# A change to a kernel

A Trainium2 kernel in raw Bass. Each change is traced through the code before it is run; then its result is given, and at the end why.

## The inputs

From the reference program:

~~~python
kernel_name = 'mk_seq_postln_d1_jaxref_r4_d14bf5'
~~~

The reference program's inputs, by name, type and shape:

~~~text
L0_attn_x: float32 [2, 4096, 256]
L0_attn_Wq: float32 [256, 256]
L0_attn_bq: float32 [256]
L0_attn_Wk: float32 [256, 256]
L0_attn_bk: float32 [256]
L0_attn_Wv: float32 [256, 256]
L0_attn_bv: float32 [256]
L0_attn_Wo: float32 [256, 256]
L0_attn_bo: float32 [256]
L0_ffn_W_r: float32 [256, 256]
L0_ffn_W_k: float32 [256, 256]
L0_ffn_W_v: float32 [256, 256]
L0_ffn_mu_r: float32 [256]
L0_ffn_mu_k: float32 [256]
~~~

## The kernel

This version passes the check below. Parts that the changes do not touch are left out, as marked.

~~~python
from contextlib import ExitStack
import concourse.bass as bass
from concourse import mybir
F32 = mybir.dt.float32
BF16 = mybir.dt.bfloat16
F16 = mybir.dt.float16
I32 = mybir.dt.int32
ALU = mybir.AluOpType
ACT = mybir.ActivationFunctionType
NB, L, D, H, DH = 2, 4096, 256, 16, 16
NT = L // 128
U = max(1, min(512, int(0.6 * 512)))
SCALE = 0.25
EPS = 1e-5
A_COLS = (U + 15) // 16
# ... lines 16 to 22 stand in the diff
PVLAG = 6
class Engine:
    def __init__(self, sem):
        self.sem, self.n, self.q, self.seen = sem, 0, [], {}
    def waits(self, toks):
        for t in toks:
            if t is None:
                continue
            s, v = t
            if self.seen.get(id(s), 0) < v:
                self.seen[id(s)] = v
                self.q.append(("w", s, v))
    def do(self, f, *toks):
        self.waits(toks)
        self.n += 1
        self.q.append(("i", f, self.sem, 1))
        return (self.sem, self.n)
    def quiet(self, f, *toks):
        self.waits(toks)
        self.q.append(("i", f, None, 0))
    def run(self, e):
        for item in self.q:
            if item[0] == "w":
                e.wait_ge(item[1], item[2])
            else:
                r = item[1](e)
                if item[2] is not None:
                    r.then_inc(item[2], item[3])
class Line:
    def __init__(self, sem):
        self.sem, self.n = sem, 0
    def dma(self, eng, f, *toks):
        eng.waits(toks)
        self.n += 16
        eng.q.append(("i", f, self.sem, 16))
        return (self.sem, self.n)
    @property
    def all(self):
        return (self.sem, self.n) if self.n else None
class Ring:
    def __init__(self, slots):
        self.slots, self.free, self.i = slots, [()] * len(slots), 0
    def take(self):
        s = self.i % len(self.slots)
        self.i += 1
        return s, self.slots[s], self.free[s]
def attention_rwkv(nc, x, Wq, bq, Wk, bk, Wv, bv, Wo, bo, W_r, W_k, W_v, mu_r, mu_k, out):
    ctx = ExitStack()
    with ctx:
        def sb(name, shape, dt=F32):
            return ctx.enter_context(nc.sbuf_tensor(name, shape, dt))
        def sem(name):
            return ctx.enter_context(nc.semaphore(name))
        def line(name):
            return Line(sem(name))
        pe, act, dve, pool, sp = (Engine(sem("s_" + n)) for n in ("pe", "act", "dve", "pool", "sp"))
        QSC = nc.dram_tensor("QSC", [NB, 3, D, L], BF16, kind="Internal").ap()
        KTC = nc.dram_tensor("KTC", [NB, 3, D, L], BF16, kind="Internal").ap()
        KSC = nc.dram_tensor("KSC", [NB, 3, 2, D, L // 2], BF16, kind="Internal").ap()
        QN, AO = ([nc.dram_tensor(f"{n}{b}", [L, w], F32, kind="Internal").ap() for b in range(NB)]
                  for n, w in (("QN", H * (DH + 1)), ("AO", D)))
        IDX = nc.dram_tensor("IDX", [len(GROUPS), 8, 384], I32, kind="Internal").ap()
# ... lines 85 to 92 left out
        AB = [sb(f"AB{i}", [128, 1024]) for i in range(3)]
        JK = [sb(f"JK{i}", [128, 1024], BF16) for i in range(2)]
        E = [sb(f"E{i}", [128, U]) for i in range(NE)]
        EH = [E[i][:].bitcast(BF16).rearrange("p (u w) -> p u w", w=2)[:, :, 1] for i in range(NE)]
        W2 = {n: sb("W_" + n, [128, 2, D]) for n in ("k", "o", "rT", "kT", "vT")}
        WH = {n: (sb(f"W{n}h", [128, 2, D], F16), sb(f"W{n}l", [128, 2, D], F16)) for n in ("k", "q", "v")}
# ... lines 99 to 103 left out
        bvb = sb("bvb", [128, D])
        bob = sb("bob", [128, D])
        zero = sb("zero", [128, D])
# ... lines 107 to 116 left out
        OB = SCR[:, 0:2048].bitcast(F16).rearrange("p (a n) -> p a n", a=16)
        OA = SCR[:, 2048:4608].bitcast(F16).rearrange("p (a n) -> p a n", a=A_COLS)
# ... lines 119 to 121 left out
        EL = [SCR[:, 6936 + 154 * i:7090 + 154 * i].bitcast(F16)[:, 0:U] for i in range(NE)]
# ... lines 123 to 125 left out
        SS = [sb(f"S{g}", [128, NT, n]) for g, (_, _, n) in enumerate(GROUPS)]
        dif = sb("dif", [128, NT, 8])
        msk = sb("msk", [128, NT, 8], BF16)
        msk2 = sb("msk2", [128, NT, 8], BF16)
        msk3 = sb("msk3", [128, NT, 8], BF16)
# ... lines 131 to 143 stand in the diff
        rec = sb("rec", [128, 3])
        osum = sb("osum", [128, 3, DH])
        OG = [sb(f"OG{i}", [128, 3, DH]) for i in range(2)]
        room = [0]
        def ff_tiles(count, w=D):
# ... lines 149 to 158 stand in the diff
        CP = ctx.enter_context(nc.psum_tensor("CP", [128, 2, 512], F32))
        BP = ctx.enter_context(nc.psum_tensor("BP", [128, 512], F32))
        PV = ctx.enter_context(nc.psum_tensor("PV", [128, 512], F32))
        DP = ctx.enter_context(nc.psum_tensor("DP", [128, 2, 1024], F32))
        C = Ring([CP[:, i, :] for i in range(2)])
        B = Ring([BP[:], PV[:]])
        DR = Ring([DP[:, i, :] for i in range(2)])
        spent = [0.0]
        def charge(a, b):
            n = 1
            for w in b.shape[1:]:
                n *= w
            spent[0] += max(n, 64) * (4 if a.dtype == F32 else 1) / 2400.0
# ... lines 172 to 180 stand in the diff
                    pe.quiet(f)
# ... lines 182 to 196 stand in the diff
            s, slot, free = ring.take()
            pe.waits((free if free and isinstance(free[0], tuple) else (free or None,)) + toks)
            for n, (o, a, i) in enumerate(trs):
                spent[0] += 128 / 2400.0
# ... lines 201 to 212 left out
        pool.do(lambda e: e.affine_select(out=ident[:], in_=ident[:], compare_op=ALU.not_equal, fill=1.0, base=0,
                                          pattern=[[-1, 128]], channel_multiplier=1), t)
        t = pool.do(lambda e: e.affine_select(out=trib[:], in_=onesb[:], compare_op=ALU.is_ge, fill=0.0, base=0,
# ... lines 216 to 224 left out
        def wload(dst, src):
            return l_w.dma(sp, lambda e: e.dma_start(dst, src))
        wraw = {"k": W2["k"][:], "q": QS[1][:, 0:1024].bitcast(F32).rearrange("p (k n) -> p k n", k=2),
                "v": QS[1][:, 1024:2048].bitcast(F32).rearrange("p (k n) -> p k n", k=2)}
        for d, w in ((wraw["k"], Wk), (wraw["q"], Wq), (wraw["v"], Wv), (W2["o"][:], Wo)):
            wload(d, w.rearrange("(k p) n -> p k n", p=128))
        raw = {"rT": (AB[0], W_r), "kT": (AB[1], W_k), "vT": (AB[2], W_v)}
# ... lines 232 to 239 left out
        t_w = l_w.all
        t_wh = {}
        for n, sc in (("k", WS / 2), ("q", WS), ("v", WS)):
            w, (wh, wl) = wraw[n], WH[n]
            t = pool.do(lambda e, w=w, sc=sc: e.tensor_scalar(w, w, sc, 0.0, ALU.mult, ALU.add), t_w)
            t = pool.do(lambda e, w=w, wh=wh: e.tensor_copy(wh[:], w), t)
            t_wh[n] = pool.do(lambda e, w=w, wh=wh, wl=wl: e.tensor_tensor(wl[:], w, wh[:], ALU.subtract), t)
        pool.do(lambda e: e.tensor_scalar(cols[:, BK], cols[:, BK], WS / 2, None, ALU.mult), t_w)
        pool.do(lambda e: e.tensor_scalar(cols[:, MR1], cols[:, MR], -1.0, 1.0, ALU.mult, ALU.add))
        t_cols = pool.do(lambda e: e.tensor_scalar(cols[:, MK1], cols[:, MK], -1.0, 1.0, ALU.mult, ALU.add))
        t_ffw = None
        for n, (buf, w) in raw.items():
            src = buf[:, 0:512].rearrange("p (k c) -> p k c", k=2)
            trs = [(lambda s, i=i, j=j: s[:, (2 * i + j) * 128:(2 * i + j + 1) * 128],
                    src[:, j, 128 * i:128 * i + 128], ident[:]) for i in range(2) for j in range(2)]
            s, slot, tp = turn(C, trs, t_w, t_id)
            t_ffw = C.free[s] = act.do(lambda e, n=n, slot=slot: e.activation(
                W2[n][:].rearrange("p k c -> p (k c)"), slot, ACT.Copy, scale=0.5 if n == "vT" else 1.0), tp)
        zs = zero[:].unsqueeze(1).broadcast_to([128, NT, D])
        for b in range(NB):
            l_z.dma(sp, lambda e, b=b: e.dma_start(AO[b].rearrange("(t p) c -> p t c", p=128), zs), t_zero)
# ... lines 261 to 268 left out
        now = {"fast": True, "main": True}
        def dup(e, o, v):
            return e.tensor_scalar(o, v, 1.0, 0.0, ALU.mult, ALU.add)
        def split(src, *src_t):
# ... lines 273 to 275 left out
            old = l_s[i].all
            fast = now["fast"]
            d = dve if fast else pool
            cp = (lambda o, v, *w: act.do(lambda e: e.copy(o, v), *w)) if fast else \
                 (lambda o, v, *w: pool.do(lambda e: dup(e, o, v), *w))
            t1 = cp(hi, src, old, *src_t)
            t2 = d.do(lambda e: e.tensor_tensor(kr, src, hi, ALU.subtract), t1, t_kf[0], *src_t)
            t3 = cp(mid, kr, t2)
            t4 = d.do(lambda e: e.tensor_tensor(lo, kr, mid, ALU.subtract), t3, old)
            t_kf[0] = t4
            return i, (t1, t3, t4)
        def parts(o, n, cs, ws, moving):
            mms = []
            for j, (xa, wi) in enumerate(((XH, 0), (XL, 0), (XH, 1))):
                for k in range(2):
                    xv, wv = xa[:, k, cs], WH[n][wi][:, k, ws]
                    a, b_ = (wv, xv) if moving else (xv, wv)
                    mms.append((o, a, b_, (j, k) == (0, 0), (j, k) == (2, 1)))
            return mms
        t_qn = [None]
        def project(b):
            xb = x[b]
            def load_x(c):
                i = c % 2
                l_x[i].dma(sp, lambda e: e.dma_start(
# ... lines 301 to 303 left out
            t_qz = pool.do(lambda e: e.memset(qn[:, :, :, DH:DH + 1], 0.0), l_q[0].all, t_xin[0], *(
# ... lines 305 to 326 left out
            mms = [(lambda s, h=h: s[:, h:h + 1], W2["k"][:, k, 128 * h:128 * h + 128], xbar[:, k:k + 1], k == 0, k == 1)
# ... lines 328 to 334 left out
            for half in range(2):
# ... lines 336 to 340 left out
                for c in range(4):
                    w = (t_sh, t_kf[0], t_qn[0], t_xin[0])
                    s, slot, tp = yield from fill_slowly(B, mms_of("k", c + 4), t_xt, t_xl, t_wh["k"])
                    t1 = B.free[s] = act.do(lambda e, slot=slot, sh=sh: e.activation(
                        kt[:, 512:1024], slot, ACT.Identity, bias=sh), tp, *w)
                    yield
                    s, slot, tp = yield from fill_slowly(B, mms_of("k", c))
                    t2 = B.free[s] = dve.do(lambda e, slot=slot, sh=sh: e.tensor_scalar(
                        kt[:, 0:512], slot[:, 0:512], sh, None, ALU.add), tp, *w)
                    en = dve if now["fast"] else pool
                    t3 = en.do(lambda e: e.tensor_tensor(kf[:, 0:512], kt[:, 0:512], kt[:, 512:1024], ALU.add),
                               t1, t2, t_kf[0], t_qn[0])
                    t4 = en.do(lambda e: e.tensor_tensor(kf[:, 512:1024], kt[:, 0:512], kt[:, 512:1024], ALU.subtract))
                    yield
                    i, ts = split(kf, t3, t4)
                    for m in range(3):
                        l_s[i].dma(sp, lambda e, m=m, i=i, c=c, hs=hs: e.dma_start(
                            KSC[b, m, :, hs, c * 512:(c + 1) * 512].rearrange("m p n -> p m n"),
                            sp3[i][m].rearrange("p (m n) -> p m n", m=2)), ts[m])
                    for _ in range(5):
                        yield
                    i, ts = split(kt, t1, t2)
                    for m in range(3):
                        l_s[i].dma(sp, lambda e, m=m, i=i, c=c, hs=hs: e.dma_start(
                            KTC[b, m, hs, :].rearrange("p (m n) -> p m n", m=2)[:, :, c * 512:(c + 1) * 512],
                            sp3[i][m].rearrange("p (m n) -> p m n", m=2)), ts[m])
                    for _ in range(5):
                        yield
                for c in range(4):
                    for j in range(2):
                        s, slot, tp = yield from fill_slowly(B, mms_of("q", 2 * c + j), t_wh["q"])
                        t = B.free[s] = act.do(lambda e, slot=slot, bqc=bqc, j=j: e.activation(
# ... lines 373 to 376 left out
                    for m in range(3):
                        l_s[i].dma(sp, lambda e, m=m, i=i, c=c, hs=hs: e.dma_start(
# ... lines 379 to 381 left out
                    for j in range(2):
# ... lines 383 to 386 left out
                        tq = B.free[s] = act.do(lambda e, slot=slot, j=j: e.copy(
                            qn[:, 4 * j:4 * j + 4, :, 0:DH], slot.rearrange("p (j h d) -> p j h d", j=4, d=DH)), tp,
                            l_q[0].all, t_qz)
                        yield
                    l_q[0].dma(sp, lambda e, c=c, half=half: e.dma_start(
                        QN[b][c * 1024:(c + 1) * 1024, 136 * half:136 * half + 136].rearrange("(j p) c -> p j c", p=128),
                        qn.rearrange("p j h d -> p j (h d)")), tq)
                    for _ in range(4):
                        yield
                ready[b, half] = (l_s[0].all, l_s[1].all)
            ready["v", b] = (l_q[0].all,)
        vs_free = [None]
        t_vs = {}
        def values(b):
            for t in range(NT):
                s, slot, tp = fill(B, parts(lambda s: s[:, 0:D], "v", slice(128 * t, 128 * t + 128), slice(0, D), False),
                                   t_wh["v"])
                sv = slot[:, 0:D].rearrange("p (h d) -> p h d", d=DH)
                ta = act.do(lambda e, sv=sv, t=t: e.mul(VS[:, t, :, 0:DH], sv, 1.0 / WS), tp, vs_free[0], t_const)
                tb = dve.do(lambda e, sv=sv, t=t: e.scalar_tensor_tensor(
                    out=VS[:, t, :, DH:2 * DH], in0=sv, scalar=1.0 / WS, in1=VS[:, t, :, 0:DH],
                    op0=ALU.mult, op1=ALU.subtract), ta, vs_free[0])
                B.free[s] = (ta, tb)
# ... lines 410 to 417 left out
        def load_stack(ln, rows, w):
            for r, v in enumerate(rows):
                ln.dma(sp, lambda e, v=v: e.dma_start(*v), *w)
        def load_head(n):
# ... lines 422 to 425 left out
            load_stack(l_k[i], [(KS[i][16 * r:16 * r + 16, :, :], KSC[b, m, :, hr, :].rearrange("m p n -> p m n"))
                                for r, m in enumerate(KORD)], w)
            load_stack(l_k[i], [(QS[i][16 * r:16 * r + 16, :], QSC[b, m, hr, :]) for r, m in enumerate(QORD)], w)
        t_sp_free = [None]
        def here():
            return tuple((e.sem, e.n) for e in (pe, act, dve, pool) if e.n)
        def period(n, g, hl, t, u):
# ... lines 433 to 436 left out
            ld = l_k[i].all
            ab, jk = AB[k % 3], JK[k % 2]
            for j in range(2):
                c0 = 1024 * u + 512 * j
                s, slot, tp = fill(C, [(lambda s: s, q, KS[i][0:96, 1, c0:c0 + 512], True, True)], ld)
                ta = C.free[s] = act.do(lambda e, slot=slot, j=j, ab=ab: e.activation(
                    ab[:, 512 * j:512 * j + 512], slot, ACT.Abs), tp, t_ab[k % 3], t_ffw)
            mms = [(lambda s, j=j: s[:, 512 * j:512 * j + 512], q,
                    KS[i][0:96, 0, 1024 * u + 512 * j:1024 * u + 512 * j + 512], True, True) for j in range(2)]
            s, slot, tp = fill(DR, mms)
            t_head[i] = tp
            w = t_sp_free[0] if (t, u, hl) == (0, 0, 0) else None
            td = dve.do(lambda e, slot=slot: e.tensor_tensor_reduce(
                out=jk[:], in0=slot, in1=ab[:], scale=1.0, scalar=-3.0e38, op0=ALU.add, op1=ALU.max,
                accum_out=SPr[:, t, hl, u:u + 1]), tp, ta, t_jk[k % 2], w)
            DR.free[s] = t_ab[k % 3] = t_jk[k % 2] = td
            return td
        l_m = line("l_m")
        l_i = line("l_i")
# ... lines 456 to 463 stand in the diff
                r = m[:, t:t + 1, :].broadcast_to([128, NT - 1 - t, n])
                mms.append((lambda s, t=t: s[:, (t + 1) * n:NT * n], onesb[:], r, False, t == NT - 2))
            return fill(B, mms, tm, t_id)
        def capture(g, t_spars):
            n = GROUPS[g][2]
            sg = SS[g][:]
            t = dve.do(lambda e: e.scalar_tensor_tensor(
                out=sg, in0=SPr[:, :, 0:n, 0], scalar=0.0, in1=SPr[:, :, 0:n, 1], op0=ALU.max, op1=ALU.max),
                t_spars)
# ... lines 473 to 479 stand in the diff
            m1, m2, m3 = (m[:].rearrange("p t h -> p (t h)")[:, 0:NT * n].rearrange("p (t h) -> p t h", h=n)
                          for m in (msk, msk2, msk3))
            cd = cand[:, 0:n]
            cf = cand[:].bitcast(F32)[:, 0:n].unsqueeze(1).broadcast_to([128, NT, n])
            t = t_s
            for h in range(n):
                c0 = (h0 + h) * (DH + 1) + DH
                t_m = l_m.dma(sp, lambda e, h=h, c0=c0: e.dma_start(
                    QN[b][:, c0:c0 + 1].rearrange("(t p) o -> p t o", p=128), sg[:, :, h:h + 1]), t, *ready["v", b])
            t = dve.do(lambda e: e.memset(cd, 1 << 30))
# ... lines 490 to 540 stand in the diff
                t = dve.do(lambda e, j=j: e.tensor_scalar(OB[:, j, 0:NT * n], fb[:, 0:NT * n], float(j), None,
# ... lines 542 to 555 stand in the diff
            for h in range(n):
                mms = [(lambda s: s[0:A_COLS, 0:16], OA[:, :, n * j + h], OB[:, :, n * j + h], j == 0, j == NT - 1)
                       for j in range(NT)]
                s, slot, tp = fill(B, mms, t_a, t_b)
# ... lines 560 to 591 stand in the diff
                for h in range(ha, hb):
                    for c, (_, w) in enumerate(CH):
                        k = 3 * h + c
                        l_g.dma(pool, lambda e, k=k, w=w: e.indirect_dma_start(
                            out=QG[0:w, k, :], out_offset=None, in_=QNr[b],
                            in_offset=bass.IndirectOffsetOnAxis(ap=ixf[0:w, k:k + 1], axis=0)),
                            t, t_m, st["qst"], (pool.sem, pool.n), *ready["v", b])
                        yield "wait"
            def arrange(ha, hb):
# ... lines 601 to 603 left out
                t = pool.do(lambda e: dup(e, z[0], q), l_g.all, st["qst"])
# ... lines 605 to 612 left out
                t = pool.do(lambda e: e.tensor_scalar(mr, m, -0.5, 0.0, ALU.mult, ALU.add))
                t = pool.do(lambda e: e.tensor_copy(mz[0], mr), t)
                t = pool.do(lambda e: e.tensor_tensor(mr, mr, mz[0], ALU.subtract), t)
                t = pool.do(lambda e: e.tensor_copy(mz[1], mr), t)
# ... lines 617 to 629 stand in the diff
                while len(pend) > lim:
                    j, tile, te = pend.pop(0)
                    first, last = tile == 0, tile == 2 * 16 - 1
                    pe.quiet(lambda e, j=j, tile=tile, first=first: e.matmul(
                        PV[0:2 * DH + 1, 0:U], VS[:, tile, h, :], EH[j], start=first, stop=False),
                        te, *(st["pv"] if first else ()), *t_vs[b])
                    spent[0] += 2 * U / 2400.0
                    tp = pe.do(lambda e, j=j, tile=tile, last=last: e.matmul(
                        PV[0:2 * DH + 1, 0:U], VS[:, tile, h, :], EL[j], start=False, stop=last))
                    st["e"][j] = tp
                    st["pvt"] = tp
            def load_ka(h):
                hr = slice(16 * h, 16 * h + 16)
                load_stack(l_a, [(KA[16 * r:16 * r + 16, :], KTC[b, m, hr, :]) for r, m in enumerate(KORD)],
                           (st["ka"], t_const) + ready[b, h // 8])
            for hl in range(n):
# ... lines 646 to 650 left out
                trs = [(lambda s, a=a, w=w: s.bitcast(BF16)[:, a:a + w], QST[0:w, 3 * hl + c, :],
                        identb[0:w, 0:w]) for c, (a, w) in enumerate(CH[:2])]
                trs.append((lambda s: s.bitcast(BF16)[:, 256:256 + CH[2][1] + 1], QST[0:52, 3 * hl + 2, :],
                            identb[0:52, 0:52]))
                s, slot, tp = turn(C, trs, t_q, t_id)
                st["qst"] = tp
# ... lines 657 to 663 stand in the diff
                                            QT[i][0:99, 0:U], True, True)], t2, ld)
                    j = st["ne"] % NE
                    st["ne"] += 1
                    te = B.free[s] = act.do(lambda e, slot=slot, j=j: e.activation(
                        E[j][:], slot[:, 0:U], ACT.Exp, scale=2 * SCALE / WS), tp, st["e"][j])
                    te = (pool if now["main"] or (j % 3 == 0 and not (hs < n and hl == 0)) else dve).do(lambda e, j=j: e.tensor_tensor(
# ... lines 670 to 677 stand in the diff
                    yield
# ... lines 679 to 685 stand in the diff
                s, slot, tp = turn(B, trs, t)
                st["ot"][i] = tp
                sv = slot[:, 0:192].rearrange("p (c d) -> p c d", c=3)
                t1 = dve.do(lambda e, sv=sv: e.reciprocal(rec[:], sv[:, :, 2 * DH]), tp, st.get("rec"))
                t = dve.do(lambda e, sv=sv: e.tensor_copy(osum[:], sv[:, :, 0:DH]), st.get("rec"))
                t = dve.do(lambda e, sv=sv: e.tensor_tensor(osum[:], osum[:], sv[:, :, DH:2 * DH], ALU.add), t)
                B.free[s] = t
                t = dve.do(lambda e, i=i: e.tensor_tensor(
                    OG[i][:], osum[:], rec[:].unsqueeze(2).broadcast_to([128, 3, DH]), ALU.mult),
                    t, t1, l_o[i].all)
                st["rec"] = t
                bv3 = bvb[:, DH * h:DH * h + DH].unsqueeze(1).broadcast_to([128, 3, DH])
                t = pool.do(lambda e, i=i, bv3=bv3: e.tensor_tensor(OG[i][:], OG[i][:], bv3, ALU.add), t, t_w)
                for c, (_, w) in enumerate(CH):
# ... lines 700 to 727 stand in the diff
                if not tail:
# ... lines 729 to 735 stand in the diff
                else:
                    t = pool.do(lambda e: e.tensor_scalar(dst, src, r[:, 0:1], r[:, 1:2], ALU.mult, ALU.add), *toks)
                T["n", q] = t
                return t
            def stats(src, q, *toks):
                i = q % 2
                t = dve.do(lambda e: e.bn_stats(fst[:, i, :], src), *toks, *g(("st", i)))
                t = T["st", i] = dve.do(lambda e: e.bn_aggr(fmv[:, q, :], fst[:, i, :]), t, *g(("n", q)))
# ... lines 744 to 749 stand in the diff
            def f1(t):
                i, j = t % 3, t % 2
                s, slot, tp = turn(B, [(lambda s, k=k: s[:, 128 * k:128 * k + 128],
                                        fao[i][:, 128 * k:128 * k + 128], ident[:]) for k in range(2)], *g(("ld", t)))
                T["T0", t] = tp
                T["aT", t] = B.free[s] = act.do(lambda e: e.copy(
                    faT[j].rearrange("p k n -> p (k n)"), slot[:, 0:256]), tp, *g(("yp", t - 2)))
# ... lines 757 to 771 stand in the diff
                                        fx1[t % 4][:, 128 * k:128 * k + 128], ident[:]) for k in range(2)],
                                   *g(("x1", t)))
                T["T1", t] = tp
# ... lines 775 to 781 stand in the diff
                                fmp[m][:, k, :], x1T[i][:, k, 0:128], cols[:, cb.start + k:cb.start + k + 1]),
                                ta, t_cols, *g(("mx", t - 1)))
            def f5(t):
                i, j = t % 3, t % 2
                cur, prv = x1T[i][:, :, 1:129], x1T[i][:, :, 0:128]
                for m, (ca, cb) in enumerate(((MR, MR1), (MK, MK1))):
# ... lines 788 to 794 stand in the diff
                        else:
                            pool.do(lambda e, m=m, k=k, cb=cb: e.tensor_scalar(
                                fmp[m][:, k, :], prv[:, k, :], cols[:, cb.start + k:cb.start + k + 1], 0.0,
                                ALU.mult, ALU.add), *w, t_cols)
# ... lines 799 to 847 stand in the diff
        lanes = {"s": [], "a": [], "b": []}
        def step(lane):
            q = lanes[lane]
            while q:
                try:
                    return next(q[0]) or "work"
                except StopIteration:
                    q.pop(0)
            return None
        def until(key):
            while key not in ready:
                assert step("b")
        done = {}
        def select_job(g):
            while (1, 1) not in ready:
# ... lines 863 to 881 stand in the diff
        t_cap = {}
        lanes["b"] += [project(0)]
        until((0, 0))
        now["fast"] = False
# ... lines 886 to 888 left out
        credit = 0.0
        def background():
# ... lines 891 to 898 stand in the diff
                if n + 1 < NB * H:
                    until(((n + 1) // H, (n + 1) % H // 8))
                    load_head(n + 1)
                for t in range(NT):
                    for u in range(2):
                        td = period(n, g, hl, t, u)
                        credit = min(credit + BUDGET, 4 * BUDGET)
                        credit -= background()
# ... lines 907 to 913 stand in the diff
            ring.slots += [DP[:, m, 0:512], DP[:, m, 512:1024]]
            ring.free += [DR.free[m]] * 2
        now["main"] = False
        more = True
        while more:
# ... lines 919 to 928 stand in the diff
        ctx.enter_context(nc.allow_non_contiguous_dma(reason="columns, indices and maxima are small"))
        block = ctx.enter_context(nc.Block())
# ... lines 931 to 934 left out
        block.sync(sp.run)
_INS = ['L0_attn_x', 'L0_attn_Wq', 'L0_attn_bq', 'L0_attn_Wk', 'L0_attn_bk', 'L0_attn_Wv', 'L0_attn_bv',
        'L0_attn_Wo', 'L0_attn_bo', 'L0_ffn_W_r', 'L0_ffn_W_k', 'L0_ffn_W_v', 'L0_ffn_mu_r', 'L0_ffn_mu_k']
def kernel(**inputs):
    import numpy as np
    import concourse.bacc as bacc
    from concourse.bass_utils import run_bass_kernel_spmd as run
    nc = bacc.Bacc("TRN2", target_bir_lowering=False, num_devices=1)
    arrays, args = {}, []
    for name in _INS:
        a = np.ascontiguousarray(inputs[name])
        arrays[f"in_{name}"] = a
        args.append(nc.dram_tensor(f"in_{name}", a.shape, F32, kind="ExternalInput").ap())
    out = nc.dram_tensor("out_0", (NB, L, D), F32, kind="ExternalOutput").ap()
# ... lines 949 to 951 left out
~~~

## The check

Each version is built for the chip and then run in the instruction-level simulator with its race detector on. The run must end, and the outputs must be finite and agree with the reference within bounds. A version can fail by a data race, a semaphore race, a deadlock, NaN or inf, wrong values, a read of memory that it has not written, or a refusal by the build. The simulator fills memory that was never written with NaN and refuses most reads of bytes that still belong to an earlier tile.

## Change 1, to the kernel above

~~~diff
--- before.py
+++ after.py
@@ -16,7 +16,8 @@
 CH = [(0, 128), (128, 128), (256, U - 256)]
 KORD = [0, 1, 0, 2, 0, 1]
 QORD = [0, 0, 1, 0, 2, 1]
-GROUPS = [(0, 0, 8), (0, 8, 8), (1, 0, 8), (1, 8, 4), (1, 12, 4)]
+GROUPS = [(0, 0, 6), (0, 6, 6), (0, 12, 4), (1, 0, 6), (1, 6, 6), (1, 12, 4)]
+G1 = 3
 BUDGET = 0.55
 WS = 64.0
 NE = 10
@@ -131,13 +132,14 @@
         cand = sb("cand", [128, 8], I32)
         vbit = sb("vbit", [128, 8], I32)
         need = sb("need", [128, 8])
+        cntb = sb("cntb", [128, 8])
         slotf = dif
         sloti = sb("sloti", [128, NT, 8], I32)
         sla = sloti
         slb = sb("slb", [128, NT, 8], I32)
         hoff = sb("hoff", [A_COLS, 8, 16], I32)
         idw = sb("idw", [A_COLS, 8, 16], I32)
-        idxs = [sb(f"idxs{i}", [128, 8, 3], I32) for i in range(2)]
+        idxs = [sb(f"idxs{i}", [128, 8, 3], I32) for i in range(len(GROUPS))]
         MH = sb("MH", [128, 24])
         QT = [sb(f"QT{i}", [128, 320], BF16) for i in range(2)]
         OT = [sb(f"OT{i}", [2 * DH + 1, 384]) for i in range(2)]
@@ -149,10 +151,11 @@
             tiles = [XT[:, room[0] + w * i:room[0] + w * (i + 1)] for i in range(count)]
             room[0] += w * count
             return tiles
-        fx, fao, fh, fx1, fo, fr = ff_tiles(3), ff_tiles(3), ff_tiles(2), ff_tiles(4), ff_tiles(2), ff_tiles(2)
+        fx, fao, fh, fx1, fr = ff_tiles(3), ff_tiles(3), ff_tiles(2), ff_tiles(4), ff_tiles(2)
         faT, fm0, fm1, fk, fk2 = ([c.rearrange("p (k n) -> p k n", k=2) for c in ff_tiles(2)] for _ in range(5))
         fmp = [c.rearrange("p (k n) -> p k n", k=2) for c in ff_tiles(2)]
         x1T = [c.rearrange("p (k n) -> p k n", k=2) for c in ff_tiles(3, 258)]
+        fo = [*ff_tiles(2), W2["k"][:, 0, :], W2["k"][:, 1, :]]
         fst = sb("fst", [128, 2, 6])
         fmv = sb("fmv", [128, 4, 2])
         frs = sb("frs", [128, 4, 2])
@@ -172,9 +175,10 @@
         def fill(ring, mms, *toks):
             s, slot, free = ring.take()
             pe.waits((free if free and isinstance(free[0], tuple) else (free or None,)) + toks)
-            for n, (o, a, b, st, en) in enumerate(mms):
+            for n, (o, a, b, first, last) in enumerate(mms):
                 charge(a, b)
-                f = lambda e, o=o(slot), a=a, b=b, st=st, en=en: e.matmul(o, a, b, start=st, stop=en)
+                f = lambda e, o=o(slot), a=a, b=b, first=first, last=last: e.matmul(
+                    o, a, b, start=first, stop=last)
                 if n == len(mms) - 1:
                     t = pe.do(f)
                 else:
@@ -182,15 +186,18 @@
             return s, slot, t
         def fill_slowly(ring, mms, *toks):
             s, slot, free = ring.take()
+            st["open"] = True
             pe.waits((free if free and isinstance(free[0], tuple) else (free or None,)) + toks)
-            for n, (o, a, b, st, en) in enumerate(mms):
+            for n, (o, a, b, first, last) in enumerate(mms):
                 charge(a, b)
-                f = lambda e, o=o(slot), a=a, b=b, st=st, en=en: e.matmul(o, a, b, start=st, stop=en)
+                f = lambda e, o=o(slot), a=a, b=b, first=first, last=last: e.matmul(
+                    o, a, b, start=first, stop=last)
                 if n == len(mms) - 1:
                     t = pe.do(f)
+                    st["open"] = False
                 else:
                     pe.quiet(f)
-                    if n % 2:
+                    if now["main"] and (n % 2 or (a.dtype == F32 and len(mms) == 2)):
                         yield
             return s, slot, t
         def turn(ring, trs, *toks):
@@ -456,8 +463,8 @@
         l_g = line("l_g")
         l_a = line("l_a")
         l_o = [line(f"l_o{i}") for i in range(2)]
-        st = {"ka": None, "qt": [None, None], "pv": (), "lent": True, "e": [None] * NE, "ne": 0, "na": 0,
-              "ot": [None, None], "qst": None, "og": None, "idx": [(), ()], "ix": None}
+        st = {"ka": None, "qt": [None, None], "pv": (), "lent": True, "open": False, "e": [None] * NE, "ne": 0, "na": 0,
+              "ot": [None, None], "qst": None, "og": None, "ix": None}
         def prefix(m, n, tm):
             mms = [(lambda s: s[:, 0:NT * n], trib[:], m, True, False)]
             for t in range(NT - 1):
@@ -473,7 +480,6 @@
             t_sp_free[0] = t
             return t
         def select(g, t_s):
-            slow = 1
             b, h0, n = GROUPS[g]
             edge = here()
             sg = SS[g][:]
@@ -490,51 +496,56 @@
             tp_free = None
             for bit in range(30, -1, -1):
                 t1 = dve.do(lambda e: e.tensor_tensor(m1, sg, cf, ALU.is_ge), t, t_s, tp_free, *edge)
-                if slow:
-                    for w in (16, 8, 4):
-                        t1 = (pool if g < 2 else dve).do(lambda e, w=w: e.tensor_tensor(m1[:, 0:w, :], m1[:, 0:w, :], m1[:, w:2 * w, :],
-                                                                    ALU.add), t1)
-                    for _ in range(4 if now["main"] else 2):
-                        yield "wait"
+                for w in (16, 8, 4):
+                    t1 = (pool if g < G1 else dve).do(lambda e, w=w: e.tensor_tensor(m1[:, 0:w, :], m1[:, 0:w, :], m1[:, w:2 * w, :],
+                                                                ALU.add), t1)
+                for _ in range(4 if now["main"] else 2):
+                    yield "wait"
                 w = 4
                 s, slot, tp = fill(B, [(lambda s: s[:, 0:n], onesb[:], m1[:, j, :], j == 0, j == w - 1)
                                         for j in range(w)], t1)
                 tp_free = tp
-                t2 = B.free[s] = dve.do(lambda e, slot=slot, bit=bit: e.tensor_scalar(
-                    vbit[:, 0:n], slot[:, 0:n], float(U), float(1 << bit), ALU.is_lt, ALU.mult), tp)
+                if now["main"] and not st["lent"]:
+                    tp = B.free[s] = act.do(lambda e, slot=slot: e.copy(cntb[:, 0:n], slot[:, 0:n]), tp, t)
+                    yield "wait"
+                    t2 = dve.do(lambda e, bit=bit: e.tensor_scalar(
+                        vbit[:, 0:n], cntb[:, 0:n], float(U), float(1 << bit), ALU.is_lt, ALU.mult), tp)
+                else:
+                    t2 = B.free[s] = dve.do(lambda e, slot=slot, bit=bit: e.tensor_scalar(
+                        vbit[:, 0:n], slot[:, 0:n], float(U), float(1 << bit), ALU.is_lt, ALU.mult), tp)
                 t = dve.do(lambda e, bit=bit: e.scalar_tensor_tensor(
                     out=cd, in0=vbit[:, 0:n], scalar=(1 << bit) >> 1, in1=cd,
                     op0=ALU.bitwise_xor, op1=ALU.bitwise_xor), t2)
             t1 = dve.do(lambda e: e.tensor_tensor(m1, sg, cf, ALU.is_gt), t, tp_free)
             t2 = dve.do(lambda e: e.tensor_tensor(m2, sg, cf, ALU.is_equal))
-            for _ in range(3 * slow):
+            for _ in range(3):
                 yield "wait"
             s, slot, tp = fill(B, [(lambda s: s[:, 0:n], onesb[:], m1[:, j, :], j == 0, j == NT - 1)
                                     for j in range(NT)], t1)
             t = B.free[s] = dve.do(lambda e, slot=slot: e.tensor_scalar(need[:, 0:n], slot[:, 0:n], -1.0, float(U),
                                                               ALU.mult, ALU.add), tp)
+            yield "wait"
             s, slot, tp = prefix(m2, n, t2)
             nb = need[:, 0:n].unsqueeze(1).broadcast_to([128, NT, n])
             t = B.free[s] = dve.do(lambda e, slot=slot: e.tensor_tensor(
                 m3, slot[:, 0:NT * n].rearrange("p (t h) -> p t h", h=n), nb, ALU.is_le), tp, t)
             t = dve.do(lambda e: e.tensor_tensor(m3, m3, m2, ALU.mult), t)
             t = dve.do(lambda e: e.tensor_tensor(m3, m3, m1, ALU.add), t)
-            for _ in range(2 * slow):
+            for _ in range(2):
                 yield "wait"
             s, slot, tp = prefix(m3, n, t)
             sf, si = (q[:].rearrange("p t h -> p (t h)")[:, 0:NT * n] for q in (slotf, sloti))
             ai, bi = (q[:].rearrange("p t h -> p (t h)")[:, 0:NT * n] for q in (sla, slb))
             m3f = msk3[:].rearrange("p t h -> p (t h)")[:, 0:NT * n]
             t = B.free[s] = dve.do(lambda e, slot=slot: e.tensor_tensor(sf, slot[:, 0:NT * n], m3f, ALU.mult), tp)
-            if slow:
-                yield "wait"
+            yield "wait"
             t = dve.do(lambda e: e.tensor_scalar(si, sf, -1.0, None, ALU.add), t)
             t2 = dve.do(lambda e: e.tensor_scalar(bi, si, 15, None, ALU.bitwise_and), t)
             t1 = dve.do(lambda e: e.tensor_scalar(ai, si, 4, None, ALU.arith_shift_right), t2)
             t1 = pool.do(lambda e: dup(e, fa[:, 0:NT * n], ai), t1)
             t2 = pool.do(lambda e: dup(e, fb[:, 0:NT * n], bi), t2)
             tk = tokc[:].unsqueeze(2).broadcast_to([128, NT, n])
-            for _ in range(2 * slow):
+            for _ in range(2):
                 yield "wait"
             t_m2 = []
             for j in range(16):
@@ -542,14 +553,14 @@
                                                           ALU.is_equal), t2, *edge)
                 v = OB[:, j, 0:NT * n].rearrange("p (t h) -> p t h", h=n)
                 t_b = pool.do(lambda e, v=v: e.tensor_tensor(v, v, tk, ALU.mult), t)
-                if slow and j % 4 == 3:
+                if j % 4 == 3:
                     yield "wait"
             for j in range(A_COLS):
                 t_a = dve.do(lambda e, j=j: e.tensor_scalar(OA[:, j, 0:NT * n], fa[:, 0:NT * n], float(j), None,
                                                             ALU.is_equal), t1)
-                if slow and j % 4 == 3:
+                if j % 4 == 3:
                     yield "wait"
-            for _ in range(3 * slow):
+            for _ in range(3):
                 yield "wait"
             t_ho = pool.do(lambda e: e.iota(hoff[:], pattern=[[1, 8], [0, 16]], base=16 * (L // 2) + h0,
                                             channel_multiplier=0), *edge)
@@ -560,32 +571,30 @@
                 t = B.free[s] = dve.do(lambda e, slot=slot, h=h: e.scalar_tensor_tensor(
                     out=idw[:, h, :], in0=slot[0:A_COLS, 0:16], scalar=16.0, in1=hoff[:, h, :],
                     op0=ALU.mult, op1=ALU.add), tp, l_i.all, t_ho)
-                if slow:
-                    yield "wait"
+                yield "wait"
             st["ix"] = tp
             t = l_i.dma(sp, lambda e: e.dma_start(
                 IDX[g, 0:n, 0:16 * A_COLS].rearrange("h (a b) -> a h b", b=16), idw[:, 0:n, :]), t)
-            ix = idxs[g % 2]
+            ix = idxs[g]
             tw = t
             for c, (a0, w) in enumerate(CH):
                 t = l_i.dma(sp, lambda e, c=c, a0=a0, w=w: e.dma_start(
-                    ix[0:w, 0:n, c], IDX[g, 0:n, a0:a0 + w].rearrange("h s -> s h")), tw, *st["idx"][g % 2])
+                    ix[0:w, 0:n, c], IDX[g, 0:n, a0:a0 + w].rearrange("h s -> s h")), tw)
             sel[g] = (t, t_m)
         sel = {}
-        def attend(g, slow):
+        def attend(g):
             b, h0, n = GROUPS[g]
             t, t_m = sel[g]
-            ix = idxs[g % 2]
-            if st["lent"]:
-                st["lent"] = False
-                B.slots.pop(1)
-                f = B.free.pop(1)
-                st["pv"] = f if not f or isinstance(f[0], tuple) else (f,)
+            ix = idxs[g]
+            st["lent"] = False
+            B.slots.pop(1)
+            f = B.free.pop(1)
+            st["pv"] = f if not f or isinstance(f[0], tuple) else (f,)
             if g == 0:
                 edge = here()
                 pool.do(lambda e: e.memset(QG, 0.0), *edge)
                 pool.do(lambda e: e.memset(QST, 0.0))
-            for _ in range(6 * slow):
+            for _ in range(6):
                 yield "wait"
             ixf = ix[:].rearrange("p h c -> p (h c)")
             def gather(ha, hb):
@@ -617,13 +626,13 @@
                 return pool.do(lambda e: e.tensor_tensor(mz[2], mr, mz[1], ALU.subtract), t)
             hs = n if now["main"] else 1
             yield from gather(0, hs)
-            for _ in range(3 * slow):
+            for _ in range(3):
                 yield "wait"
             t_q = arrange(0, hs)
             if hs < n:
                 for _ in gather(hs, n):
                     pass
-            for _ in range((8 if now["main"] else 0) * slow):
+            for _ in range((8 if now["main"] else 0)):
                 yield
             pend = []
             def flush(lim, h):
@@ -657,7 +666,7 @@
                 t2 = C.free[s] = act.do(lambda e, slot=slot, i=i: e.copy(QT[i][:, 0:U], slot.bitcast(BF16)[:, 0:U]),
                                         tp, st["qt"][i])
                 ld = l_a.all
-                for _ in range(4 * slow):
+                for _ in range(4):
                     yield
                 for kc in range(NT):
                     s, slot, tp = fill(B, [(lambda s: s[:, 0:U], KA[0:99, 128 * kc:128 * kc + 128],
@@ -670,8 +679,7 @@
                         EL[j], E[j][:], EH[j], ALU.subtract), te, st["e"][j])
                     pend.append((j, kc, te))
                     flush(PVLAG, h)
-                    if slow:
-                        yield
+                    yield
                 st["ka"] = st["qt"][i] = tp
                 while pend:
                     flush(max(0, len(pend) - (2 if now["main"] else 8)), h)
@@ -679,7 +687,7 @@
                 t = act.do(lambda e, i=i: e.copy(OT[i][:, 0:U], PV[0:2 * DH + 1, 0:U]), st["pvt"],
                            st["ot"][i], t_const)
                 st["pv"] = (t,)
-                for _ in range(2 * slow):
+                for _ in range(2):
                     yield
                 trs = [(lambda s, c=c: s[:, 64 * c:64 * c + 2 * DH + 1], OT[i][:, 128 * c:128 * c + 128],
                         ident[0:2 * DH + 1, 0:2 * DH + 1]) for c in range(3)]
@@ -700,28 +708,25 @@
                     l_o[i].dma(pool, lambda e, i=i, c=c, w=w, k=3 * hl + c: e.indirect_dma_start(
                         out=AOr[b], out_offset=bass.IndirectOffsetOnAxis(ap=ixf[0:w, k:k + 1], axis=0),
                         in_=OG[i][0:w, c, :], in_offset=None), t, l_z.all)
-                if slow:
-                    yield
-            st["scat"] = st["idx"][g % 2] = (l_o[0].all, l_o[1].all)
+                yield
+            st["scat"] = (l_o[0].all, l_o[1].all)
             vs_free[0] = st["pvt"]
+            st["lent"] = True
+            B.slots.insert(1, PV[:])
+            B.free.insert(1, st["pv"])
         l_f = [line(f"l_f{i}") for i in range(3)]
         l_out = [line(f"l_out{i}") for i in range(4)]
-        def feed(b, scat, slow):
-            tail = not slow
+        def feed(b, scat):
             xb = x[b]
             edge = here()
             for e in (act, dve, pool, sp):
                 e.waits(edge)
             pool.do(lambda e: e.memset(x1T[0][:, :, 0:1], 0.0))
             T = {}
-            nf = 2
-            fos = list(fo)
-            if tail:
-                nf = 4
-                fos += [AB[0][:, 0:D], AB[0][:, D:2 * D]]
+            late = {}
             def g(*keys):
                 return tuple(T.get(k) for k in keys)
-            def rstd(t, q):
+            def rstd(t, q, tail):
                 v, r = fmv[:, q, :], frs[:, q, :]
                 t = pool.do(lambda e: e.tensor_scalar(r[:, 0:1], v[:, 1:2], EPS, None, ALU.add), t, *g(("n", q)))
                 t = pool.do(lambda e: e.tensor_tensor(r[:, 0:1], r[:, 0:1], halfc[:], ALU.pow), t)
@@ -729,7 +734,7 @@
                     t = pool.do(lambda e: e.tensor_tensor(r[:, 1:2], v[:, 0:1], r[:, 0:1], ALU.mult), t)
                     t = pool.do(lambda e: e.tensor_scalar(r[:, 1:2], r[:, 1:2], -1.0, 0.0, ALU.mult, ALU.add), t)
                 return t
-            def norm(src, dst, q, *toks):
+            def norm(src, dst, q, tail, *toks):
                 v, r = fmv[:, q, :], frs[:, q, :]
                 if tail:
                     t = dve.do(lambda e: e.tensor_scalar(dst, src, v[:, 0:1], r[:, 0:1], ALU.subtract, ALU.mult), *toks)
@@ -744,6 +749,7 @@
                 return t
             def f0(t):
                 i = t % 3
+                late[t] = not now["main"]
                 l_f[i].dma(sp, lambda e: e.dma_start(fx[i], xb[128 * t:128 * t + 128, :]),
                            *scat, *g(("y", t - 3), ("T0", t - 3), ("xb", t - 3)))
                 T["ld", t] = l_f[i].dma(sp, lambda e: e.dma_start(fao[i], AO[b][128 * t:128 * t + 128, :]))
@@ -757,15 +763,15 @@
                 T["xb", t] = pool.do(lambda e: e.tensor_tensor(fx[i], fx[i], bob[:], ALU.add), *g(("ld", t)), t_w)
             def f2(t):
                 i, j = t % 3, t % 2
-                s, slot, tp = fill(B, [(lambda s: s[:, 0:D], faT[j][:, k, :], W2["o"][:, k, :], k == 0, k == 1)
+                s, slot, tp = yield from fill_slowly(B, [(lambda s: s[:, 0:D], faT[j][:, k, :], W2["o"][:, k, :], k == 0, k == 1)
                                         for k in range(2)], t_w, *g(("aT", t)))
                 T["yp", t] = tp
                 t1 = T["y", t] = B.free[s] = dve.do(lambda e: e.tensor_tensor(
                     fh[j], slot[:, 0:D], fx[i], ALU.add), tp, *g(("xb", t), ("x1", t - 2)))
-                T["s1", t] = rstd(stats(fh[j], j, t1), j)
+                T["s1", t] = rstd(stats(fh[j], j, t1), j, late[t])
             def f3(t):
                 j = t % 2
-                T["x1", t] = norm(fh[j], fx1[t % 4], j, *g(("s1", t), ("o2", t - 4), ("T1", t - 4)))
+                T["x1", t] = norm(fh[j], fx1[t % 4], j, late[t], *g(("s1", t), ("o2", t - 4), ("T1", t - 4)))
             def f4(t):
                 i = t % 3
                 s, slot, tp = turn(B, [(lambda s, k=k: s[:, 128 * k:128 * k + 128],
@@ -775,7 +781,7 @@
                 sv = slot[:, 0:256].rearrange("p (k n) -> p k n", k=2)
                 ta = act.do(lambda e: e.copy(x1T[i][:, :, 1:129], sv), tp, *g(("mx", t - 3), ("mx", t - 2)))
                 T["x1T", t] = B.free[s] = act.do(lambda e: e.copy(x1T[(t + 1) % 3][:, :, 0:1], sv[:, :, 127:128]))
-                if tail:
+                if late[t]:
                     for m, cb in enumerate((MR1, MK1)):
                         for k in range(2):
                             T["fmp", t] = act.do(lambda e, m=m, k=k, cb=cb: e.mul(
@@ -788,7 +794,7 @@
                     fm = (fm0, fm1)[m][j]
                     w = g(("x1T", t), ("fmp", t), ("mx", t - 1), ("r", t - 2), ("k", t - 2))
                     for k in range(2):
-                        if tail:
+                        if late[t]:
                             T["mx", t] = dve.do(lambda e, m=m, k=k, ca=ca, fm=fm: e.scalar_tensor_tensor(
                                 out=fm[:, k, :], in0=cur[:, k, :], scalar=cols[:, ca.start + k:ca.start + k + 1],
                                 in1=fmp[m][:, k, :], op0=ALU.mult, op1=ALU.add), *w)
@@ -799,49 +805,51 @@
                             tq = pool.do(lambda e, k=k, ca=ca, fm=fm: e.tensor_scalar(
                                 fm[:, k, :], cur[:, k, :], cols[:, ca.start + k:ca.start + k + 1], 0.0, ALU.mult,
                                 ALU.add))
-                    if not tail:
+                    if not late[t]:
                         T["mx", t] = pool.do(lambda e, m=m, fm=fm: e.tensor_tensor(fm, fm, fmp[m], ALU.add), tq)
             def f6(t):
                 j = t % 2
-                s, slot, tp = fill(B, [(lambda s: s[:, 0:D], fm0[j][:, k, :], W2["rT"][:, k, :], k == 0, k == 1)
+                s, slot, tp = yield from fill_slowly(B, [(lambda s: s[:, 0:D], fm0[j][:, k, :], W2["rT"][:, k, :], k == 0, k == 1)
                                        for k in range(2)], t_ffw, *g(("mx", t)))
                 T["r", t] = tp
                 T["th", t] = B.free[s] = act.do(lambda e: e.activation(fr[j], slot[:, 0:D], ACT.Tanh, scale=0.5),
                                                 tp, *g(("o1", t - 2)))
-                s2, slot2, tp = fill(B, [(lambda s, m=m: s[:, 128 * m:128 * m + 128],
+                yield
+                s2, slot2, tp = yield from fill_slowly(B, [(lambda s, m=m: s[:, 128 * m:128 * m + 128],
                                           W2["kT"][:, k, 128 * m:128 * m + 128], fm1[j][:, k, :], k == 0, k == 1)
                                          for m in range(2) for k in range(2)])
                 T["k", t] = tp
                 tk = B.free[s2] = act.do(lambda e: e.activation(
                     fk[j].rearrange("p k n -> p (k n)"), slot2[:, 0:256], ACT.Relu), tp, *g(("sq", t - 2)))
-                if tail:
+                if late[t]:
                     T["sq", t] = act.do(lambda e: e.activation(fk2[j], fk[j], ACT.Square), tk, *g(("v", t - 2)))
                 else:
                     T["sq", t] = pool.do(lambda e: e.tensor_tensor(fk2[j], fk[j], fk[j], ALU.mult), tk,
                                          *g(("v", t - 2)))
             def f7(t):
-                i, j = t % nf, t % 2
-                s, slot, tp = fill(B, [(lambda s: s[:, 0:D], fk2[j][:, k, :], W2["vT"][:, k, :], k == 0, k == 1)
+                i, j = t % 4, t % 2
+                s, slot, tp = yield from fill_slowly(B, [(lambda s: s[:, 0:D], fk2[j][:, k, :], W2["vT"][:, k, :], k == 0, k == 1)
                                         for k in range(2)], *g(("sq", t)))
                 T["v", t] = tp
                 t1 = T["o1", t] = B.free[s] = dve.do(lambda e: e.scalar_tensor_tensor(
-                    out=fos[i], in0=fr[j], scalar=1.0, in1=slot[:, 0:D], op0=ALU.add, op1=ALU.mult),
-                    tp, l_out[i].all, *g(("th", t), ("o3", t - nf)))
-                T["o2", t] = (dve if tail else pool).do(lambda e: e.tensor_tensor(
-                    fos[i], fos[i], fx1[t % 4], ALU.add), t1)
+                    out=fo[i], in0=fr[j], scalar=1.0, in1=slot[:, 0:D], op0=ALU.add, op1=ALU.mult),
+                    tp, l_out[i].all, *g(("th", t), ("o3", t - 4)))
+                T["o2", t] = (dve if late[t] else pool).do(lambda e: e.tensor_tensor(
+                    fo[i], fo[i], fx1[t % 4], ALU.add), t1)
             def f8(t):
-                i, j = t % nf, t % 2
-                T["s2", t] = rstd(stats(fos[i], 2 + j, *g(("o2", t))), 2 + j)
+                i, j = t % 4, t % 2
+                T["s2", t] = rstd(stats(fo[i], 2 + j, *g(("o2", t))), 2 + j, late[t])
             def f9(t):
-                i, j = t % nf, t % 2
-                tn = T["o3", t] = norm(fos[i], fos[i], 2 + j, *g(("s2", t)))
-                l_out[i].dma(sp, lambda e: e.dma_start(out[b, 128 * t:128 * t + 128, :], fos[i]), tn)
+                i, j = t % 4, t % 2
+                tn = T["o3", t] = norm(fo[i], fo[i], 2 + j, late[t], *g(("s2", t)))
+                l_out[i].dma(sp, lambda e: e.dma_start(out[b, 128 * t:128 * t + 128, :], fo[i]), tn)
             stages = [f0, f1, f2, f3, f4, f5, f6, f7, f8, f9]
             for k in range(NT + len(stages) - 1):
                 for n, f in reversed(list(enumerate(stages))):
                     if 0 <= k - n < NT:
-                        f(k - n)
-                        yield
+                        yield from f(k - n) or ()
+                        if n in (8, 7, 6, 4, 2, 0):
+                            yield
         def drain(job):
             for _ in job:
                 pass
@@ -863,19 +871,16 @@
                 yield "wait"
             yield from select(g, t_cap[g])
         def attend_job(g):
-            while g not in sel:
-                yield "wait"
-            yield from attend(g, 1 if g + 1 < len(GROUPS) else 0)
+            while g not in sel or st["open"]:
+                yield "wait"
+            yield from attend(g)
             done[g] = st["scat"]
         def rest():
-            while 1 not in done:
-                yield "wait"
-            st["lent"] = True
-            B.slots.append(PV[:])
-            B.free.append(st["pv"])
+            while G1 - 1 not in done:
+                yield "wait"
             yield from values(1)
-            yield from feed(0, done[1], 1)
             done["v"] = True
+            yield from feed(0, done[G1 - 1])
         def wait_values():
             while "v" not in done:
                 yield "wait"
@@ -891,8 +896,8 @@
             step("s")
             s0 = spent[0]
             for lane in ("a", "b"):
-                if spent[0] - s0 < credit and step(lane) != "work":
-                    pass
+                if spent[0] - s0 < credit and (lane == "a" or st["lent"] or st["open"]):
+                    step(lane)
             return spent[0] - s0
         for g, (b, h0, cnt) in enumerate(GROUPS):
             for hl in range(cnt):
@@ -907,7 +912,7 @@
                 n += 1
             t_cap[g] = capture(g, td)
             lanes["s"].append(select_job(g))
-            if g == 2:
+            if g == G1:
                 lanes["a"].append(wait_values())
             lanes["a"].append(attend_job(g))
         for ring, m in ((C, 0), (B, 1)):
@@ -919,10 +924,11 @@
             more = step("s") is not None
             for _ in range(2):
                 more = step("a") is not None or more
-            more = step("b") is not None or more
-        B.slots += C.slots + [PV[:]]
-        B.free += C.free + [st["pv"]]
-        for _ in feed(1, st["scat"], 0):
+            for _ in range(2):
+                more = step("b") is not None or more
+        B.slots += C.slots
+        B.free += C.free
+        for _ in feed(1, st["scat"]):
             pass
         for ln in (l_w, l_z, l_m, l_i, l_g, *l_s, *l_q, l_a, *l_o, *l_f, *l_out):
             sp.waits([ln.all])
~~~

### Trace

1. The hunks in order.
- GROUPS goes from five to six entries, and `G1 = 3` is new.
- `cntb` is added, and `idxs` becomes one buffer per group.
- `fo` becomes four tiles, two of them `W2["k"]` halves.
- `fill`/`fill_slowly` rename loop names. `fill_slowly` sets `st["open"]` and yields inside F32 pairs only while `now["main"]`.
- `select` drops `slow`, adds an ACT copy into `cntb`, and adds a yield before the first prefix.
- `attend` always pops PV from B, and reinserts it at the end.
- `feed` uses a per-tile `late[t]`, generator stages and four `fo` slots.
- `rest`, `background` and the final loops are regated.

2. Group coverage. Batch 0 covers 0-5, 6-11, 12-15, and batch 1 the same. Widths sum to 32, as before, so the `SS` total is unchanged. The buffers of width 8 hold n=6. Prefix uses 32*6=192 PSUM columns, inside one bank. `IDX` is sized by `len(GROUPS)`. `idxs` grows from 192 to 576 bytes per partition and `cntb` adds 32, so growth is small. `ready[b, h // 8]` is keyed by head, so a group crossing head 8 is harmless.

3. Does the removed wait `*st["idx"][g % 2]` matter? It protected an index buffer from reuse. Now `ix = idxs[g]` is written only once per group, so there is no earlier reader. It closes.

4. Who else uses `W2["k"]`? It feeds the `xbar` matmuls of `project`. `feed(0)` follows `values(1)`, which needs batch 1's XH/XL, so project(1) was issued earlier. `feed` makes act, dve, pool and sp wait for `edge = here()`, which includes PE's count, before `o1` writes `fo[2]`. Lines 886 to 888 are left out; select is in any case held on `(1, 1) not in ready`.

5. Can an open accumulation be overwritten? f2 takes B slot s at counter i, issues matmul 0 and yields. `B.free[s]` is stale until matmul 1. If two other fills came, i+2 would land on the same bank.
- A step of select makes at most one fill: four yields separate the bits, three precede the count, the new `yield "wait"` separates count from prefix, two precede the next prefix, and each head yields.
- Lane a cannot start attention: `while g not in sel or st["open"]`.
- Is lane b resumed at the next background call? One F32 matmul of 256 columns costs 256*4/2400=0.427; the two 128-column ones of f6 cost the same. Opening needs credit above what was already spent, so credit afterwards exceeds -0.43, and adding 0.55 makes it positive. `st["open"]` admits lane b.
So only one select fill falls between, on the other slot: BP and PV are different banks. Counter i+2 then finds the fresh free token.

6. The switch to `now["main"] = False` with a fill open. B grows from two to four slots. The open slot is i%2 and the one possible select fill uses (i+1)%4, whose parity differs. Lane b then finishes it, and later fills do not yield. No collision.

7. Lending PV. `pop(1)` needs PV at index 1. At start B is [BP, PV]; each attend pops it and its end does `B.slots.insert(1, PV[:])` with `B.free.insert(1, st["pv"])`. The saved token is the ACT copy that reads PV, as `(t,)`, a form `fill` and `turn` accept. On loan back, `st["pv"]` holds the last reader and the first flush waits for it. If main ends mid-attend, B is [BP, DPa, DPb] and insertion gives [BP, PV, DPa, DPb]. During main, lane b is stepped with PV away only if open, which was false at the start. Before feed(1), only C's slots are added, since PV is already in B; nothing is duplicated.

8. Bit search with `cntb`. ACT waits `tp, t`; t is DVE's later xor, so the previous read of `cntb` is done. DVE's `vbit` waits for ACT's token. PE reuse waits for the same ACT token. ACT may read PSUM and write SBUF. The first bit writes before it reads.

9. Mixed tiles in feed: tile t-1 early on pool, tile t late on ACT/DVE.
- `fmp`: f5(t-1) runs before f4(t) in a round, and ACT's `mul` waits `("mx", t - 1)`, the last of pool's two adds that read the `fmp` tiles.
- `x1T`: rewrites wait mx of t-3 and t-2; late mx follows the ACT products through `("fmp", t)`.
- `fh`: f2 waits `("x1", t - 2)` whichever engine made it.
- `fmv`/`frs`: writers wait `("n", q)`; `fst` waits `("st", i)`.
- `fk2`: waits `("v", t - 2)`; `fk` waits `("sq", t - 2)`.
- `fx1[t % 4]`: f3 waits o2 and T1 of t-4; f7(t-4) precedes f3(t) within the round, so the token exists.

10. `fo` ring of four. f7(t) waits `l_out[i].all` and `("o3", t - 4)`. f9(0) runs at k=9, f7(4) at k=11. The middle pair f9(12)/f7(16) is k=21/23, and the last, f9(27)/f7(31), 36/38. Each `l_out` line has one store in flight.

11. Generators: `yield from f(k - n) or ()` takes None from plain stages and iterates the others. Skipped yields after stages 1, 3, 5, 9 only merge steps; the costs stay below 0.55, so step 5 holds.

12. Lanes. attend 2 sets done[2] with PV lent; lane a then sits in `wait_values`, appended before attend_job(3). Lane b runs values(1), guarded by `vs_free`, sets `done["v"]`, and then feeds. Scatter tokens in done[2] are cumulative, and the DVE multiply that writes OG ahead of each later scatter waits `l_o[i].all`, so later increments cannot fill the wait. No circular wait appears.

13. Forecast. The riskiest access is the F32 accumulation left open in B while select fills the same ring. It is closed by the `st["open"]` gate, the credit arithmetic and the added `yield "wait"`. The mixed `late` tiles close through their tokens. What remains is unseen lines and the SBUF total. A pass is expected.

Verdict before the run: it passes the check (chance of passing: 80 in 100).

### Result

The version passed the check.

## Why change 1 passed

A near version was refused by the build:

~~~text
AssertionError: ran out of SBUF while allocating tensor fo1 (dt.float32[128, 256]); need 1024B, have 800B (base=228544, top=229344)
  line 953, in kernel: attention_rwkv(nc, *args, out)
  line 158, in attention_rwkv: fo = [*ff_tiles(1), *(sb(f"fo{i}", [128, D])[:] for i in range(3))]
  line 158, in <genexpr>: fo = [*ff_tiles(1), *(sb(f"fo{i}", [128, D])[:] for i in range(3))]
  line 74, in sb: return ctx.enter_context(nc.sbuf_tensor(name, shape, dt))
~~~

From that version to this one:

~~~diff
--- before.py
+++ after.py
@@ -156,5 +156,5 @@
         fmp = [c.rearrange("p (k n) -> p k n", k=2) for c in ff_tiles(2)]
         x1T = [c.rearrange("p (k n) -> p k n", k=2) for c in ff_tiles(3, 258)]
-        fo = [*ff_tiles(1), *(sb(f"fo{i}", [128, D])[:] for i in range(3))]
+        fo = [*ff_tiles(2), W2["k"][:, 0, :], W2["k"][:, 1, :]]
         fst = sb("fst", [128, 2, 6])
         fmv = sb("fmv", [128, 4, 2])
@@ -176,7 +176,8 @@
             s, slot, free = ring.take()
             pe.waits((free if free and isinstance(free[0], tuple) else (free or None,)) + toks)
-            for n, (o, a, b, st, en) in enumerate(mms):
+            for n, (o, a, b, first, last) in enumerate(mms):
                 charge(a, b)
-                f = lambda e, o=o(slot), a=a, b=b, st=st, en=en: e.matmul(o, a, b, start=st, stop=en)
+                f = lambda e, o=o(slot), a=a, b=b, first=first, last=last: e.matmul(
+                    o, a, b, start=first, stop=last)
                 if n == len(mms) - 1:
                     t = pe.do(f)
@@ -188,7 +189,8 @@
             st["open"] = True
             pe.waits((free if free and isinstance(free[0], tuple) else (free or None,)) + toks)
-            for n, (o, a, b, st, en) in enumerate(mms):
+            for n, (o, a, b, first, last) in enumerate(mms):
                 charge(a, b)
-                f = lambda e, o=o(slot), a=a, b=b, st=st, en=en: e.matmul(o, a, b, start=st, stop=en)
+                f = lambda e, o=o(slot), a=a, b=b, first=first, last=last: e.matmul(
+                    o, a, b, start=first, stop=last)
                 if n == len(mms) - 1:
                     t = pe.do(f)
~~~

The easiest place to break is the four-slot output ring. The deciding rule comes from the message: every `sb` tensor must fit in what is left of SBUF. The near version allocated `fo0`, `fo1` and `fo2` separately. `fo0` fitted, then `fo1` needed 1024 bytes and 800 remained, so before `fo0` there were 1824 bytes, against 3072 wanted.

Here `fo = [*ff_tiles(2), W2["k"][:, 0, :], W2["k"][:, 1, :]]` adds no tensor. The `ff_tiles` total matches the passing kernel's, which also had `fo` at `ff_tiles(2)`.

The borrowed halves must be dead first. `select_job` holds on `while (1, 1) not in ready`, and `feed(0)` follows `done[G1 - 1]`, so both projections' `xbar` matmuls are already issued. `edge = here()` then makes DVE wait for PE and Pool before `o1` writes there. Later reuse waits for `l_out[i].all`.

The near version also kept `st` as the loop name in `fill_slowly` beside `st["open"] = True`. Python makes `st` local there, so the first call would raise an error; this was not run, because the allocation failed first. Renaming to `first, last` removes it.

The open F32 pair rests on `st["open"]`, the second likely place to break. The pass covers the schedule that was built, with no general proof. The simulator pass settles nothing about the chip.

The trace in hindsight. The forecast was right. Step 4 decided it, closing the `W2["k"]` reuse by `edge`; step 10 closed slot reuse.

Step 5 holds. A head's select fill costs 32*64/2400 = 0.853 and runs before lane b is tested, but `s0 = spent[0]` is read after `step("s")`, so that cost is not set against the credit. Lane a issues no matmul while `st["open"]` is set, so lane b is resumed at the next call. Steps 6 and 11 ("so step 5 holds") and the "credit arithmetic" of step 13 lean on it.

Step 2's growth, 384 + 32 = 416 bytes, is right, but the remaining room was unseen; the message and the pass settle it. Step 4 left lines 886 to 888 open, though the `(1, 1)` gate suffices.

To carry over. When a ring gains slots by borrowing a weight buffer, check that its last readers are issued before the engine-count barrier and that the barrier precedes the first write. When an accumulation stays open across yields, count other lanes' fills, and check where the spending counter is read to see which of their costs are set against the credit.
